# A change to a kernel

A Trainium2 kernel in raw Bass. Each change is traced through the code before it is run; then its result is given, and at the end why.

## The kernel

This version passes the check below. Parts that the changes do not touch are left out, as marked.

~~~python
import math
from contextlib import ExitStack
import numpy as np
import concourse.bass as bass
from concourse import mybir
from concourse.alu_op_type import AluOpType as ALU
F32 = mybir.dt.float32
F32R = mybir.dt.float32r
I32 = mybir.dt.int32
ACT = mybir.ActivationFunctionType
AX = mybir.AxisListType
P = 128
B, SEQ, D = 8, 256, 192
TPB = SEQ // P
NT = B * TPB
DA, DB = P, D - P
NQ, NL = 6, 3
NANG = NL * 2 * NQ
VOCAB = 8000
EPS = 1e-5
TWO_PI = 2.0 * math.pi
PI_SAFE = 3.1415925
ROUND = 1.5 * 2.0 ** 23
TWO_PI_HI = 6.28125
TWO_PI_LO = TWO_PI - TWO_PI_HI
EVW = 32
NBANK = 512
def angle(layer, rz, q0=0, n=NQ):
    at = (2 * layer + rz) * NQ + q0
    return slice(at, at + n)
class Chain:
    def __init__(self, eng, sem):
        self.eng, self.sem, self.n = eng, sem, 0
    def __call__(self, ins):
        self.n += 1
        ins.then_inc(self.sem, 1)
        self.eng.wait_ge(self.sem, self.n)
    def go(self, ins):
        self.n += 1
        ins.then_inc(self.sem, 1)
        return self.n
    def after(self, n):
        self.eng.wait_ge(self.sem, n)
def statistics_on_vector(eng, link, sem, buf, stage):
    H, st, mv, rstd, nmr = buf["H"], buf["st"], buf["mv"], buf["rstd"], buf["nmr"]
    for t in range(NT):
        n = link.go(eng.bn_stats(st[:, t, :], H[:, t, :]))
    for t in range(NT):
        link.after(n - NT + 1 + t)
        m = link.go(eng.bn_aggr(mv[:, t, :], st[:, t, :]))
    link.after(m)
    eng.tensor_scalar(rstd[:, :], mv[:, :, 1], EPS, None, ALU.add).then_inc(sem["var_ready"], 1)
    eng.wait_ge(sem["std_ready"], stage + 1)
    link(eng.reciprocal(rstd[:, :], rstd[:, :]))
    link(eng.scalar_tensor_tensor(nmr[:, :], mv[:, :, 0], -1.0, rstd[:, :], ALU.mult, ALU.mult))
def root_on_scalar(eng, sem, buf, stage):
    eng.wait_ge(sem["var_ready"], stage + 1)
    eng.activation(buf["rstd"][:, :], buf["rstd"][:, :], ACT.Sqrt).then_inc(sem["std_ready"], 1)
def five(eng, out, w, xa, xb, cols, stationary_is_weight):
    pairs = [(w[0], xa[:, 0, cols]), (w[1], xa[:, 0, cols]), (w[0], xa[:, 1, cols]), (w[2], xb[:, cols]), (w[3], xb[:, cols])]
    for n, (ww, xx) in enumerate(pairs):
        a, b = (ww, xx) if stationary_is_weight else (xx, ww)
        ins = eng.matmul(out, a, b, start=n == 0, stop=n == 4)
    return ins
def circuit_on_vector(eng, link, sem, buf):
# ... lines 66 to 68 left out
    R, ZM, XP, W, U, M = buf["R"], buf["ZM"], buf["XP"], buf["W"], buf["U"], buf["M"]
    E, PP, TZ, G, OZ, OX, evp = buf["E"], buf["PP"], buf["TZ"], buf["G"], buf["OZ"], buf["OX"], buf["evp"]
    def mul(o, a, b):
        link(v.tensor_tensor(o, a, b, ALU.mult))
    def add(o, a, b):
        link(v.tensor_tensor(o, a, b, ALU.add))
    def neg(o, a):
        link(v.tensor_scalar(o, a, -1.0, None, ALU.mult))
    def wide(a, shape):
        return a.broadcast_to(shape)
    link(v.memset(W[:, :, :, :], 0.0))
# ... lines 80 to 89 left out
    link(v.scalar_tensor_tensor(red[:, 1, :, :], red[:, 0, :, :], -1.0, red[:, 0, :, :], ALU.mult, ALU.min))
    v.tensor_scalar(red[:, 1, :, :], red[:, 1, :, :], math.pi / 2, None, ALU.add).then_inc(sem["angles_ready"], 1)
    v.wait_ge(sem["trig_ready"], 2)
    mul(R[:, 0, :, :], sn[:, angle(0, 0), :], cs[:, angle(0, 1), :])
# ... lines 94 to 127 left out
    def contract(q, n):
        mul(M[:, 0:2, 0:n, :], W[:, 1::-1, 0:n, :], wide(rX[:, q, :].unsqueeze(1).unsqueeze(1), [P, 2, n, T16]))
        add(U[:, 3:0:-2, 0:n, :], W[:, 0:2, 0:n, :], M[:, 0:2, 0:n, :])
        mul(M[:, 0:2, 0:n, :], W[:, 2:4, 0:n, :], wide(R[:, 1:3, q, :].unsqueeze(2), [P, 2, n, T16]))
        mul(M[:, 2:4, 0:n, :], W[:, 2:4, 0:n, :], wide(R[:, 2:4, q, :].unsqueeze(2), [P, 2, n, T16]))
        add(U[:, 0:3:2, 0:n, :], M[:, 0:4:2, 0:n, :], M[:, 1:4:2, 0:n, :])
# ... lines 134 to 144 left out
    E_I, E_Z, E_X, E_Y = (E[:, i, :, :] for i in range(4))
    X4, Y4, I4, Z4, P1, T1 = 0, 1, 2, 3, 10, 11
    def dot(o, pairs, g=0):
        for n, (a, b) in enumerate(pairs):
            mul(o if n == 0 else G[:, g, :], a, b)
            if n:
                add(o, o, G[:, g, :])
# ... lines 152 to 188 left out
    CZ = G[:, 36:40, :]
# ... lines 190 to 246 left out
NH, HD, NC = 8, 24, 4
QD = HD // NC
NU = NC + 1
HG = 4
SROW = 3 * 32 + HD
BIAS_ROWS = 2
VBLK = 32
QSIGN = [[1, -1, -1, -1], [1, 1, -1, 1], [1, 1, 1, -1], [1, -1, 1, 1]]
VSIGN = [[1, 1, 1, 1], [1, -1, 1, -1], [1, -1, -1, 1], [1, 1, -1, -1]]
LSIGN = [[1, 1, 1, 1], [-1, 1, -1, 1], [-1, 1, 1, -1], [-1, -1, 1, 1]]
NQKV = 2 * NU * P + D
NMAX, NEXP = 3, 2
BANK_MAX, BANK_EXP, BANK_AV, BANK_MISC = 0, NMAX, NMAX + NEXP, 6
VSLOT = 4
LEAD_X, LEAD_U, LEAD_V = -12, -11, -6
LAG_MAX, LAG_EXP, LAG_AV = 8, 10, 11
LAG_PAIR, LAG_OT, LAG_PROJ = 13, 20, 22
STEPS = range(LEAD_X, NH * (B - 1) + LAG_PROJ + 1)
def head_at(s, lag):
    n = s - lag
    return (n // NH, n % NH) if 0 <= n < NH * B else None
# ... lines 268 to 287 left out
def misc_uses():
    return {item: n for n, item in enumerate(item for s in STEPS for item in misc_items(s))}
def wait_misc_done(eng, sem, n):
    eng.wait_ge(sem[f"misc_free{n % 2}"], n // 2 + 1)
# ... lines 292 to 294 left out
    QK, VS, PT, OTs, ident = buf["QK"], buf["VS"], buf["PT"], buf["OTs"], buf["ident"]
# ... lines 296 to 343 left out
        ins.then_inc(sem["misc_full"], 1)
    def scores_for_max(b, h, k):
        t, cp = k // 2, k % 2
        n = 4 * (NH * b + h) + k
        if n >= NMAX:
            eng.wait_ge(sem["mx_done"], n - NMAX + 1)
        for c in (2 * cp, 2 * cp + 1):
            ins = eng.matmul(ps[:, BANK_MAX + n % NMAX, SEQ * (c % 2):SEQ * (c % 2) + SEQ],
                             QK[0:SROW, b % 2, c, h, P * t:P * t + P], QK[0:SROW, b % 2, NC, h, :],
                             start=True, stop=True)
        ins.then_inc(sem["p1_full"], 1)
    def scores_for_exp(b, h, k):
        t, cp = k // 2, k % 2
        n = 4 * (NH * b + h) + k
        if n >= NEXP:
            eng.wait_ge(sem["exp_done"], n - NEXP + 1)
        eng.matmul(ps[:, BANK_EXP + n % NEXP, :], QK[0:SROW + BIAS_ROWS, b % 2, NC, h, P * t:P * t + P],
                   QK[0:SROW + BIAS_ROWS, b % 2, 2 * cp:2 * cp + 2, h, :], start=True, stop=True).then_inc(sem["p2_full"], 1)
# ... lines 362 to 374 left out
    eng.wait_ge(sem["wqkv_ready"], 1)
# ... lines 376 to 403 left out
    VS, PT, OTs, HL = buf["VS"], buf["PT"], buf["OTs"], buf["HL"]
# ... lines 405 to 408 left out
            eng.wait_ge(sem["misc_full"], n + 1)
        if kind == "x":
            if b:
                eng.wait_ge(sem["misc_full"], use[("v", b - 1)] + 1)
# ... lines 413 to 430 left out
    def exponentials(b, h, k):
        t, cp = k // 2, k % 2
        m = NH * b + h
        n = 4 * m + k
        eng.wait_ge(sem["p2_full"], n + 1)
        if m >= 2 and k == 0:
            eng.wait_ge(sem["av_full"], m - 1)
        eng.activation(PT[:, m % 2, t, 2 * cp:2 * cp + 2, :].rearrange("p c n -> p (c n)"), ps[:, BANK_EXP + n % NEXP, :],
                       ACT.Exp, scale=float(HD) ** -0.5).then_inc(sem["exp_done"], 1)
    def copy_out(b, h):
        n = NH * b + h
        eng.wait_ge(sem["av_full"], n + 1)
        if n >= 4:
            m = n - 4
            eng.wait_ge(sem["misc_full"], use[("pair", m // NH, m % NH // 2)] + 1)
        eng.activation(OTs[:, h % 4, :], ps[:, BANK_AV, 0:SEQ], ACT.Copy).then_inc(sem["av_out"], 1)
# ... lines 447 to 462 left out
def attention_on_vector(nc, eng, link, sem, buf, ps):
    use = misc_uses()
    H, HL = buf["H"], buf["HL"]
    hi_seen = [0]
    def hi(n=1):
        hi_seen[0] += n
        eng.wait_ge(sem["hi_ready"], hi_seen[0])
    def normalize(b):
        if b >= 2:
            eng.wait_ge(sem["misc_full"], use[("x", b - 2)] + 1)
        for t in range(TPB):
            k = TPB * b + t
            ins = eng.tensor_scalar(buf["xn"][:, b % 2, t, :], H[:, k, :], buf["rstd"][:, k:k + 1], buf["nmr"][:, k:k + 1],
                                    ALU.mult, ALU.add)
            if t < TPB - 1:
                link(ins)
            else:
                ins.then_inc(sem["xn_ready"], 1)
    def do_misc(item):
# ... lines 482 to 493 left out
        elif kind == "pair":
            k = item[2]
            eng.wait_ge(sem["misc_full"], n + 1)
            G = misc.rearrange("p (g e) -> p g e", e=8)
            link(eng.reciprocal(buf["rec"][:, :], G[:, 0:64:NC, QD]))
            link(eng.tensor_tensor(buf["rs"][:, :, :, :], buf["rec"][:, :].rearrange("p (k c) -> p k c", c=NC).unsqueeze(3).broadcast_to([P, 4, NC, NC]),
                                   buf["vsign"][:, :, :].unsqueeze(1).broadcast_to([P, 4, NC, NC]), ALU.mult))
            TM = buf["TM"]
            eng.tensor_tensor(TM[:, :, :, :, :].rearrange("p c k a e -> p k c a e"),
                              G[:, :, 0:QD].rearrange("p (k c a) e -> p k c a e", c=NC, a=NC),
                              buf["rs"][:, :, :, :].unsqueeze(4).broadcast_to([P, 4, NC, NC, QD]), ALU.mult).then_inc(free, 1)
            wait_misc_done(eng, sem, n)
            T0, T1, T2, T3 = (TM[:, c, :, :, :] for c in range(NC))
# ... lines 507 to 510 left out
            if b and k == 0:
                eng.wait_ge(sem["misc_full"], use[("ot", b - 1)] + 1)
            dst = buf["o"][:, :, 2 * HD * k:2 * HD * k + 2 * HD].rearrange("p t (h a e) -> p h t a e", h=2, a=NC)
            m = lambda a: a.rearrange("p (h t) a e -> p h t a e", h=2)
            eng.tensor_tensor(dst, m(T0), m(T3[:, :, ::-1, :]), ALU.add).then_inc(sem["o_ready"], 1)
            eng.wait_ge(sem["o_ready"], 4 * b + k + 1)
        elif kind == "max":
            eng.wait_ge(sem["misc_full"], n + 1)
            if b:
                eng.wait_ge(sem["nm_in"], 32 * b)
            M = NC * NH
            eng.tensor_scalar(buf["nm"][0:M, 0, :], misc[0:M, 0:SEQ], -1.0, None, ALU.mult).then_inc(sem["nm_ready"], 1)
            eng.wait_ge(sem["nm_ready"], b + 1)
            eng.scalar_tensor_tensor(buf["nm"][0:M, 1, :], misc[0:M, 0:SEQ], -1.0, buf["nm"][0:M, 0, :].bitcast(F32),
                                     ALU.mult, ALU.subtract).then_inc(free, 1)
        elif kind == "proj":
            eng.wait_ge(sem["misc_full"], n + 1)
            eng.wait_ge(sem["bp_added"], b + 1)
            dst = H[:, TPB * b:TPB * b + TPB, :]
            eng.tensor_tensor(dst, misc[:, 0:TPB * D].rearrange("p (t d) -> p t d", t=TPB), dst, ALU.add).then_inc(free, 1)
    def maximum(b, h, k):
        t, cp = k // 2, k % 2
        n = 4 * (NH * b + h) + k
        if b >= 2 and h == 0 and k == 0:
            eng.wait_ge(sem["misc_full"], use[("max", b - 2)] + 1)
        eng.wait_ge(sem["p1_full"], n + 1)
        eng.reduce_max(buf["mx"][:, b % 2, t, :].rearrange("p (c h) -> p c h", h=NH)[:, 2 * cp:2 * cp + 2, h],
                       ps[:, BANK_MAX + n % NMAX, :].rearrange("p (c n) -> p c n", c=2), AX.X).then_inc(sem["mx_done"], 1)
# ... lines 539 to 553 left out
def attention_on_sync(nc, eng, sem, buf):
    use = misc_uses()
    QK, HL, nm = buf["QK"], buf["HL"], buf["nm"]
    eng.wait_ge(sem["qk_clear"], 2)
    for s in STEPS:
        if ("max", (s - LAG_MAX) // NH) in misc_items(s):
# ... lines 560 to 562 left out
            if b >= 2:
                eng.wait_ge(sem["p2_full"], 4 * NH * (b - 1))
            for k in range(2):
                eng.dma_start(QK[SROW + k:SROW + k + 1, b % 2, 0:NC, :, :].bitcast(F32),
                              nm[0:NC * NH, k, :].bitcast(F32)).then_inc(sem["nm_in"], 16)
        n = s - LAG_EXP + 2 * NH - 1
        b, j = n // NH, n % NH // 2
# ... lines 570 to 573 left out
                eng.wait_ge(sem["p2_full"], 4 * (NH * (b - 2) + 2 * j + 2))
# ... lines 575 to 578 left out
GT = 4
NG = NT // GT
GW = GT * P
SPLIT = (True, False, True)
HI_BASE = (0, 2 * NG, 3 * NG)
def transposed_on_vector(eng, link, sem, buf, ps, k):
    H, xn = buf["H"], buf[f"xn{k}"]
    for t in range(NT):
        eng.tensor_scalar(xn[:, t, :], H[:, t, :], buf["rstd"][:, t:t + 1], buf["nmr"][:, t:t + 1],
                          ALU.mult, ALU.add).then_inc(sem["xt_xn"], 1)
    if SPLIT[k]:
        xa, xb = buf[f"xa{k}"], buf[f"xb{k}"]
        for g in range(NG):
            cols, bank = slice(GW * g, GW * g + GW), 2 * (g % 2)
            eng.wait_ge(sem["xt_hi"], HI_BASE[k] + 2 * (g + 1))
            eng.tensor_tensor(xa[:, 1, cols], ps[:, bank, :], xa[:, 0, cols].bitcast(F32), ALU.subtract).then_inc(sem["xt_lo"], 1)
            eng.tensor_tensor(xb[DB:P, cols], ps[0:DB, bank + 1, :], xb[0:DB, cols].bitcast(F32), ALU.subtract).then_inc(sem["xt_free"], 1)
def transposed_on_tensor(eng, sem, buf, ps, k):
    for g in range(NG):
        n, bank = NG * k + g, 2 * (g % 2)
        eng.wait_ge(sem["xt_xn"], NT * k + GT * (g + 1))
        if n >= 2:
            eng.wait_ge(sem["xt_free"], n - 1)
        for t in range(GT):
            eng.transpose(ps[:, bank, P * t:P * t + P], buf[f"xn{k}"][:, GT * g + t, 0:DA], buf["ident"][:, :])
        for t in range(GT):
            ins = eng.transpose(ps[0:DB, bank + 1, P * t:P * t + P], buf[f"xn{k}"][:, GT * g + t, DA:D], buf["ident"][:, :])
        ins.then_inc(sem["xt_full"], 1)
def transposed_on_scalar(eng, sem, buf, ps, k):
    for g in range(NG):
        cols, bank = slice(GW * g, GW * g + GW), 2 * (g % 2)
        eng.wait_ge(sem["xt_full"], NG * k + g + 1)
        if SPLIT[k]:
            eng.activation(buf[f"xa{k}"][:, 0, cols], ps[:, bank, :], ACT.Copy).then_inc(sem["xt_hi"], 1)
            eng.activation(buf[f"xb{k}"][0:DB, cols], ps[0:DB, bank + 1, :], ACT.Copy).then_inc(sem["xt_hi"], 1)
        else:
            eng.activation(buf["xtA"][:, cols], ps[:, bank, :], ACT.Copy).then_inc(sem["xt_hi"], 1)
            eng.activation(buf["xtB"][:, cols], ps[0:DB, bank + 1, :], ACT.Copy).then_inc(sem["xt_free"], 1)
def x_ready(eng, sem, k, g):
    eng.wait_ge(sem["xt_free"], NG * k + g + 1)
    eng.wait_ge(sem["xt_hi"], HI_BASE[k] + (2 if SPLIT[k] else 1) * (g + 1))
    if SPLIT[k]:
        eng.wait_ge(sem["xt_lo"], NG * (k // 2) + g + 1)
def load_runs(eng, dst, src, sem):
    eng.dma_start(dst[:, 0, :], src[0:DA, :]).then_inc(sem, 16)
    for half in range(2):
        eng.dma_start(dst[DB * half:DB * half + DB, 1, :], src[DA:D, :]).then_inc(sem, 16)
HF = 768
MF = HF // P
NCLS, NA = 6, 5
NCT = B * NCLS
LEFT = 3
def classes_of(atom):
    return slice(2 * atom, 2 * atom + 2) if atom < LEFT else slice(atom - LEFT, NCLS, 2)
def ffn0_on_sync(eng, sem, buf, io):
    wait_misc_done(eng, sem, len(misc_uses()) - 1)
    load_runs(eng, buf["w1f"], io["fc1"], sem["w1_in"])
    eng.dma_start(buf["b1"][:, :], io["fc1_b"]).then_inc(sem["b1_in"], 16)
    eng.dma_start(buf["w2"][:, :, :], io["fc2"].rearrange("(m p) d -> p m d", p=P)).then_inc(sem["w2_in"], 16)
    eng.dma_start(buf["gp"][0:NCT, :, :], io["gate_pair"]).then_inc(sem["gate_in"], 16)
    eng.dma_start(buf["bal"][0:NCT, :], io["balance"]).then_inc(sem["gate_in"], 16)
    eng.dma_start(buf["aob"][0:NCT, :, :], io["atom_out_b"]).then_inc(sem["aob_in"], 16)
    eng.dma_start(buf["ain"][:, :, 0, :], io["atom_in"][:, 0:DA, :].rearrange("a p h -> p a h")).then_inc(sem["ain_in"], 16)
    eng.dma_start(buf["ain"][0:DB + 1, :, 1, :], io["atom_in"][:, DA:D + 1, :].rearrange("a p h -> p a h")).then_inc(sem["ain_in"], 16)
    eng.dma_start(buf["aout"][:, :, :, :], io["atom_out"].rearrange("a (m p) d -> p a m d", p=P)).then_inc(sem["aout_in"], 16)
    eng.dma_start(buf["b2"][:, :], io["fc2_b"].partition_broadcast(P)).then_inc(sem["b2_in"], 16)
    for b in range(B):
        eng.dma_start(buf["hc"][NCLS * b:NCLS * b + NCLS, :], buf["H"][0:NCLS, TPB * b, :]).then_inc(sem["hc_in"], 16)
    for b in range(B):
        eng.wait_ge(sem["xt_xn"], TPB * b + 1)
        eng.dma_start(buf["xc"][NCLS * b:NCLS * b + NCLS, :], buf["xn0"][0:NCLS, TPB * b, :]).then_inc(sem["xc_in"], 16)
    eng.wait_ge(sem["cls_done"], 1)
    eng.wait_ge(sem["f0_add"], NT)
    for b in range(B):
        eng.dma_start(buf["H"][0:NCLS, TPB * b, :], buf["hc"][NCLS * b:NCLS * b + NCLS, :]).then_inc(sem["h2_in"], 16)
def ffn0_on_gpsimd(eng, link, sem, buf):
    W, wf = buf["w1"], buf["w1f"]
    eng.wait_ge(sem["w1_in"], 48)
    link(eng.tensor_copy(W[:, 0:4:2, :], wf[:, :, :]))
    eng.tensor_tensor(W[:, 1:4:2, :], wf[:, :, :], W[:, 0:4:2, :].bitcast(F32), ALU.subtract).then_inc(sem["w1_ready"], 1)
    eng.memset(buf["mh"][:, :, :, :], 0.0).then_inc(sem["mh_zero"], 1)
    eng.memset(buf["xct"][:, :, :], 1.0).then_inc(sem["xct_ones"], 1)
    eng.wait_ge(sem["b2_in"], 16)
    eng.wait_ge(sem["hc_in"], 16 * B)
    for t in range(0, NT, 2):
        eng.wait_ge(sem["xt_xn"], t + 2)
        tiles = buf["H"][:, t:t + 2, :]
        eng.tensor_tensor(tiles, tiles, buf["b2"][:, :].unsqueeze(1).broadcast_to([P, 2, D]), ALU.add).then_inc(sem["b2_added"], 1)
def ffn0_on_tensor(eng, sem, buf, ps):
    w1, w2, hid, mh, ident = buf["w1"], buf["w2"], buf["hid0"], buf["mh"], buf["ident"]
    xct = buf["xct"]
    transposed_on_tensor(eng, sem, buf, ps, 0)
    def hidden(g):
        x_ready(eng, sem, 0, g)
        for m in range(MF):
            n = MF * g + m
            if n >= 2:
                eng.wait_ge(sem["f0_act"], n - 1)
            five(eng, ps[:, 4 + n % 2, :], [w1[:, s, P * m:P * m + P] for s in range(4)], buf["xa0"], buf["xb0"],
                 slice(GW * g, GW * g + GW), True).then_inc(sem["f0_full"], 1)
    def down(g):
        eng.wait_ge(sem["f0_act"], MF * (g + 1))
        for t in range(GT):
            n = GT * g + t
            if n >= 2:
                eng.wait_ge(sem["f0_add"], n - 1)
            for m in range(MF):
                ins = eng.matmul(ps[:, 6 + n % 2, 0:D], hid[:, g % 2, m, P * t:P * t + P], w2[:, m, :],
                                 start=m == 0, stop=m == MF - 1)
            ins.then_inc(sem["f0_out"], 1)
# ... lines 689 to 692 left out
    eng.transpose(ps[:, 0, 0:NCT], buf["xc"][0:NCT, 0:DA], ident[0:NCT, 0:NCT])
    eng.transpose(ps[0:DB, 0, 64:64 + NCT], buf["xc"][0:NCT, DA:D], ident[0:NCT, 0:NCT]).then_inc(sem["xct_psum"], 1)
    hidden(1)
    eng.wait_ge(sem["xct_ready"], 2)
# ... lines 697 to 707 left out
    eng.wait_ge(sem["w2_in"], 16)
# ... lines 709 to 725 left out
    eng.activation(buf["gs"][0:NCT, 2:5], buf["gs"][0:NCT, 2:5], ACT.Sqrt).then_inc(sem["gate_root"], 1)
    eng.wait_ge(sem["gate_shift"], 1)
    eng.activation(buf["ge"][0:NCT, :], buf["gl"][0:NCT, :], ACT.Exp).then_inc(sem["gate_exp"], 1)
    eng.wait_ge(sem["b1_in"], 16)
    def gelus(g):
        for m in range(MF):
            n = MF * g + m
            eng.wait_ge(sem["f0_full"], n + 1)
            if g >= 2:
                eng.wait_ge(sem["f0_out"], GT * (g - 1))
            eng.activation(buf["hid0"][:, g % 2, m, :], ps[:, 4 + n % 2, :], ACT.Gelu, bias=buf["b1"][:, m:m + 1]).then_inc(sem["f0_act"], 1)
# ... lines 737 to 739 left out
    eng.activation(buf["xct"][:, 0, :], ps[:, 0, 0:NCT], ACT.Copy).then_inc(sem["xct_ready"], 1)
    eng.activation(buf["xct"][0:DB, 1, :], ps[0:DB, 0, 64:64 + NCT], ACT.Copy).then_inc(sem["xct_ready"], 1)
# ... lines 742 to 745 left out
        first, n = (2 * a, 2) if a < LEFT else (a - LEFT, 3)
# ... lines 747 to 754 left out
def ffn0_on_vector(eng, link, sem, buf, ps):
    wait_misc_done(eng, sem, len(misc_uses()) - 1)
    statistics_on_vector(eng, link, sem, buf, 1)
    transposed_on_vector(eng, link, sem, buf, ps, 0)
    xc, gp, gq, gs, gl, ge, gr = (buf[n] for n in ("xc", "gp", "gq", "gs", "gl", "ge", "gr"))
    C = slice(0, NCT)
# ... lines 761 to 764 left out
    link(eng.tensor_tensor(gq[C, 4, :], xc[C, :], xc[C, :], ALU.mult))
    eng.reduce_sum(gs[C, 0:5], gq[C, :, :], AX.X).then_inc(sem["gate_sq"], 1)
    eng.wait_ge(sem["gate_root"], 1)
    link(eng.tensor_scalar(gs[C, 2:5], gs[C, 2:5], 1e-12, None, ALU.max))
    link(eng.reciprocal(gs[C, 2:5], gs[C, 2:5]))
    link(eng.tensor_tensor(gl[C, :], gs[C, 0:2], gs[C, 2:4], ALU.mult))
    link(eng.scalar_tensor_tensor(gl[C, :], gl[C, :], gs[C, 4:5], buf["bal"][C, :], ALU.mult, ALU.add))
    link(eng.tensor_tensor(gr[C, 0:1], gl[C, 0:1], gl[C, 1:2], ALU.max))
    eng.tensor_scalar(gl[C, :], gl[C, :], gr[C, 0:1], None, ALU.subtract).then_inc(sem["gate_shift"], 1)
    eng.wait_ge(sem["gate_exp"], 1)
    link(eng.tensor_tensor(gr[C, 0:1], ge[C, 0:1], ge[C, 1:2], ALU.add))
# ... lines 776 to 781 left out
    def adds(g):
        for t in range(GT):
            n = GT * g + t
            eng.wait_ge(sem["f0_out"], n + 1)
            eng.wait_ge(sem["b2_added"], n // 2 + 1)
            eng.tensor_tensor(buf["H"][:, n, :], ps[:, 6 + n % 2, 0:D], buf["H"][:, n, :], ALU.add).then_inc(sem["f0_add"], 1)
    adds(0)
    adds(1)
    eng.wait_ge(sem["cand_full"], 1)
    eng.wait_ge(sem["aob_in"], 16)
    eng.wait_ge(sem["hc_in"], 16 * B)
    cand = buf["cand"]
    link(eng.tensor_tensor(cand[C, :, :], ps[C, 3, 0:2 * D].rearrange("p (r d) -> p r d", r=2), buf["aob"][C, :, :], ALU.add))
    link(eng.scalar_tensor_tensor(buf["hc"][C, :], cand[C, 0, :], gr[C, 0:1], buf["hc"][C, :], ALU.mult, ALU.add))
    eng.scalar_tensor_tensor(buf["hc"][C, :], cand[C, 1, :], gr[C, 1:2], buf["hc"][C, :], ALU.mult, ALU.add).then_inc(sem["cls_done"], 1)
    adds(2)
    adds(3)
SCW = 3 * P
def attn1_on_tensor(eng, sem, buf, ps):
    A, Bm, xn, ident = buf["xtA"], buf["xtB"], buf["xn1"], buf["ident"]
    transposed_on_tensor(eng, sem, buf, ps, 1)
    def scores(b):
        x_ready(eng, sem, 1, b // 2)
        if b >= 2:
            eng.wait_ge(sem["a1_masked"], b - 1)
        for t, (at, w) in enumerate(((0, P), (P, 2 * P))):
            rows, cols = slice(SEQ * b + P * t, SEQ * b + P * t + P), slice(SEQ * b, SEQ * b + w)
            out = ps[:, 4 + b % 2, at:at + w]
            eng.matmul(out, A[:, rows], A[:, cols], start=True, stop=False)
            ins = eng.matmul(out, Bm[:, rows], Bm[:, cols], start=False, stop=True)
        ins.then_inc(sem["a1_scores"], 1)
    scores(0)
    for b in range(B):
# ... lines 815 to 823 left out
        if b:
            eng.wait_ge(sem["a1_add"], 2 * b)
        pt = buf["pt1"][:, b % 2, :]
        eng.matmul(ps[:, 7, 0:D], pt[:, 0:P], xn[:, TPB * b, :], start=True, stop=True)
# ... lines 828 to 838 left out
        eng.wait_ge(sem["a1_pt_psum"], b + 1)
        if b >= 2:
            eng.wait_ge(sem["a1_av"], b - 1)
        eng.activation(buf["pt1"][:, b % 2, :], ps[:, 6, 0:SCW], ACT.Copy).then_inc(sem["a1_pt"], 1)
def attn1_on_vector(eng, link, sem, buf, ps):
    eng.wait_ge(sem["h2_in"], 16 * B)
    statistics_on_vector(eng, link, sem, buf, 2)
    transposed_on_vector(eng, link, sem, buf, ps, 1)
    eng.wait_ge(sem["mask_ready"], 2)
    def mask(b):
        eng.wait_ge(sem["a1_scores"], b + 1)
        if b >= 2:
            eng.wait_ge(sem["a1_exp"], 2 * (b - 1))
        eng.scalar_tensor_tensor(buf["sc1"][:, b % 2, :], ps[:, 4 + b % 2, 0:SCW], float(D) ** -0.5, buf["mask"][:, :],
                                 ALU.mult, ALU.add).then_inc(sem["a1_masked"], 1)
        eng.wait_ge(sem["a1_masked"], b + 1)
        link(eng.reduce_max(buf["m1"][:, b % 2, 0:1], buf["sc1"][:, b % 2, 0:P], AX.X))
        link(eng.reduce_max(buf["m1"][:, b % 2, 1:2], buf["sc1"][:, b % 2, P:SCW], AX.X))
        eng.tensor_scalar(buf["m1"][:, b % 2, :], buf["m1"][:, b % 2, :], -1.0, None, ALU.mult).then_inc(sem["a1_shift"], 1)
    mask(0)
    for b in range(B):
        if b + 1 < B:
            mask(b + 1)
        eng.wait_ge(sem["a1_exp"], 2 * (b + 1))
        if b:
            eng.wait_ge(sem["a1_add"], TPB * b)
        link(eng.reciprocal(buf["rec1"][:, :], buf["sum1"][:, b % 2, :]))
        eng.wait_ge(sem["a1_av"], b + 1)
        for t in range(TPB):
            h = buf["H"][:, TPB * b + t, :]
            eng.scalar_tensor_tensor(h, ps[:, 7, D * t:D * t + D], buf["rec1"][:, t:t + 1], h, ALU.mult, ALU.add).then_inc(sem["a1_add"], 1)
NE, TOPK = 8, 2
HE, HS = D, HF
HALL = NE * HE + HS
MR, MA = NE * HE // P, HALL // P
RW = NE + 2
LOROW = 32
NGATE = NE + 1
WC = HF // 2
NWC = 2 * HALL // WC
def ffn1_on_sync(eng, sem, buf, io):
    eng.wait_ge(sem["h2_in"], 16 * B)
    eng.dma_start(buf["wd"][:, :, :], io["w_down"].rearrange("(m p) d -> p m d", p=P)).then_inc(sem["wd_in"], 16)
    eng.dma_start(buf["sgb"][:, :], io["sg_b"].partition_broadcast(P)).then_inc(sem["sgb_in"], 16)
    load_runs(eng, buf["wrf"], io["router"], sem["wr_in"])
    for n in range(NWC):
        if n >= 2:
            eng.wait_ge(sem["wgu_ready"], n - 1)
        load_runs(eng, buf["wgf"][:, n % 2, :, :], io["w_gate_up"][:, WC * n:WC * n + WC], sem[f"wgu_in{n % 2}"])
def ffn1_on_gpsimd(eng, link, sem, buf, io):
    eng.wait_ge(sem["h2_in"], 16 * B)
    eng.dma_start(buf["sel"][0:2 * LOROW, :, :], io["select"]).then_inc(sem["sel_in"], 16)
    eng.memset(buf["mask"][:, :], 0.0).then_inc(sem["mask_zero"], 1)
    eng.wait_ge(sem["mask_zero"], 1)
    for k in (0, 2):
        tile = buf["mask"][:, P * k:P * k + P]
        eng.affine_select(out=tile, in_=tile, compare_op=ALU.is_ge, fill=-1e9, base=0, pattern=[[-1, P]],
                          channel_multiplier=1).then_inc(sem["mask_ready"], 1)
    eng.memset(buf["gt"][:, :].bitcast(F32), 0.0).then_inc(sem["gt_zero"], 1)
    eng.wait_ge(sem["wr_in"], 48)
    link(eng.tensor_copy(buf["wr"][:, 0:4:2, :], buf["wrf"][:, :, :]))
    eng.tensor_tensor(buf["wr"][:, 1:4:2, :], buf["wrf"][:, :, :], buf["wr"][:, 0:4:2, :].bitcast(F32), ALU.subtract).then_inc(sem["wr_ready"], 1)
    for n in range(NWC):
        eng.wait_ge(sem[f"wgu_in{n % 2}"], 48 * (n // 2 + 1))
        cols, wf, W = slice(WC * n, WC * n + WC), buf["wgf"][:, n % 2, :, :], buf["wgu"]
        link(eng.tensor_copy(W[:, 0:4:2, cols], wf))
        eng.tensor_tensor(W[:, 1:4:2, cols], wf, W[:, 0:4:2, cols].bitcast(F32), ALU.subtract).then_inc(sem["wgu_ready"], 1)
    for g in range(NG):
        for m in range(MA):
            n = MA * g + m
            eng.wait_ge(sem["f1_prod"], n + 1)
            eng.wait_ge(sem["f1_gb"], gb_count(g, m))
            if g:
                eng.wait_ge(sem["f1_out"], GT * g)
            gb = buf["gb"][:, m % 2, :] if m < MR else buf["gbs"][:, :]
            eng.tensor_tensor(buf["hid1"][:, m, :], buf["prod"][:, n % 2, :], gb, ALU.mult).then_inc(sem["f1_hid"], 1)
def gb_count(g, m):
    return (MR + 1) * g + min(m, MR) + 1
def ffn1_on_tensor(eng, sem, buf, ps):
    W, wd, hid, ident = buf["wgu"], buf["wd"], buf["hid1"], buf["ident"]
# ... lines 919 to 925 left out
    def gate_up(g, m):
        n = MA * g + m
        cols = slice(GW * g, GW * g + GW)
        if n >= 2:
            eng.wait_ge(sem["f1_silu"], n - 1)
        five(eng, ps[:, n % 2, :], [W[:, s, P * m:P * m + P] for s in range(4)], buf["xa2"], buf["xb2"], cols, True)\
            .then_inc(sem["f1_gate"], 1)
        if n >= 2:
            eng.wait_ge(sem["f1_prod"], n - 1)
        five(eng, ps[:, 2 + n % 2, :], [W[:, s, HALL + P * m:HALL + P * m + P] for s in range(4)], buf["xa2"], buf["xb2"], cols, True)\
            .then_inc(sem["f1_up"], 1)
    def spread(g, m):
        k = (MR + 1) * g + m
        if k >= 2:
            eng.wait_ge(sem["f1_gb"], k - 1)
        eng.matmul(ps[:, 4 + k % 2, :], buf["sel"][0:2 * LOROW, m, :], buf["gt"][0:2 * LOROW, GW * g:GW * g + GW],
                   start=True, stop=True).then_inc(sem["f1_spread"], 1)
    def down(g):
        for t in range(GT):
            n = GT * g + t
            if n >= 2:
                eng.wait_ge(sem["f1_add"], n - 1)
            eng.wait_ge(sem["f1_hid"], MA * (g + 1))
            for m in range(MA):
                ins = eng.matmul(ps[:, 6 + n % 2, 0:D], hid[:, m, P * t:P * t + P], wd[:, m, :], start=m == 0, stop=m == MA - 1)
            ins.then_inc(sem["f1_out"], 1)
    eng.wait_ge(sem["wd_in"], 16)
# ... lines 953 to 997 left out
def ffn1_on_vector(eng, link, sem, buf, ps):
# ... lines 999 to 1003 left out
    R = ps[:, 4, 0:NT * RW].rearrange("p (t r) -> p t r", r=RW)
# ... lines 1005 to 1024 left out
    def product(n):
        eng.wait_ge(sem["f1_up"], n + 1)
        eng.wait_ge(sem["f1_silu"], n + 1)
        if n >= 2:
            eng.wait_ge(sem["f1_hid"], n - 1)
        eng.tensor_tensor(buf["prod"][:, n % 2, :], ps[:, 2 + n % 2, :], buf["sg"][:, n % 2, :], ALU.mult).then_inc(sem["f1_prod"], 1)
# ... lines 1031 to 1043 left out
SEMS = ["ids_in", "theta_in", "angles_ready", "trig_ready", "ev_ready", "ident_zero", "ident_ready", "pw_zero", "pw_in",
# ... lines 1045 to 1056 left out
def embedding_on_tensor(eng, sem, buf, ps):
# ... lines 1058 to 1064 left out
    for c in range(4):
        eng.wait_ge(sem["evt_ready"], c + 1)
        for k in range(2):
            if c >= 2:
                eng.wait_ge(sem["h_ready"], 2 * c + k - 3)
            eng.matmul(ps[:, 1 + (2 * c + k) % 4, 0:2 * D], evt[:, c, :],
                       pw[:, 2 * k:2 * k + 2, :].rearrange("p t d -> p (t d)"), start=True, stop=True).then_inc(sem["emb_psum"], 1)
def embedding_on_scalar(eng, sem, buf, ps):
    eng.wait_ge(sem["angles_ready"], 1)
    eng.activation(buf["sn"][:, :, :], buf["red"][:, 0, :, :], ACT.Sin).then_inc(sem["trig_ready"], 1)
    eng.activation(buf["cs"][:, :, :], buf["red"][:, 1, :, :], ACT.Sin).then_inc(sem["trig_ready"], 1)
    for c in range(4):
        eng.wait_ge(sem["evt_psum"], 4)
        eng.activation(buf["evt"][:, c, :], ps[:, 0, P * c:P * c + P], ACT.Copy).then_inc(sem["evt_ready"], 1)
    for i in range(8):
        eng.wait_ge(sem["emb_psum"], i + 1)
        eng.activation(buf["H"][:, 2 * i:2 * i + 2, :].rearrange("p t d -> p (t d)"), ps[:, 1 + i % 4, 0:2 * D],
                       ACT.Copy).then_inc(sem["h_ready"], 1)
def program(nc, io, out):
    ctx = ExitStack()
    with ctx:
        def alloc(scope, buf, name, shape, dt=F32):
            buf[name] = scope.enter_context(nc.sbuf_tensor(name, shape, dt))
        sem = {n: ctx.enter_context(nc.semaphore(n)) for n in SEMS}
        buf = {}
        for name, shape, dt in (("H", [P, NT, D], F32), ("ident", [P, P], F32), ("st", [P, NT, 6], F32),
                                ("mv", [P, NT, 2], F32), ("rstd", [P, NT], F32), ("nmr", [P, NT], F32),
                                ):
            alloc(ctx, buf, name, shape, dt)
        first = ctx.enter_context(ExitStack())
        for name, shape, dt in (("wqkv", [P, 4, NQKV], F32R), ("wp", [P, 2, D], F32), ("wps", [P, 2, D], F32),
                                ("bp", [P, D], F32), ("vsign", [P, NC, NC], F32)):
            alloc(first, buf, name, shape, dt)
        with ExitStack() as scope:
            for name, shape in (("theta", [P, NT, NANG]), ("red", [P, 2, NANG, NT]), ("sn", [P, NANG, NT]),
                                ("cs", [P, NANG, NT]), ("R", [P, 5, NQ, NT]), ("ZM", [P, 4, NQ, NT]),
                                ("XP", [P, 4, NQ, NT]), ("W", [P, 4, 12, NT]), ("U", [P, 4, 12, NT]),
                                ("M", [P, 4, 12, NT]), ("E", [P, 4, 12, NT]), ("PP", [P, 3, 4, NT]),
                                ("TZ", [P, 4, NT]), ("G", [P, 48, NT]), ("OZ", [P, NQ, NT]), ("OX", [P, NQ, NT]),
                                ("evp", [P, NT, EVW]), ("evt", [P, 4, P]), ("pw", [P, 4, D]),
                                ("wf", [P, 2, NQKV]), ("wsg", [P, 2, NQKV])):
                alloc(scope, buf, name, shape)
            alloc(scope, buf, "ids", [P, NT], I32)
        with ExitStack() as scope:
            for name, shape, dt in (("QK", [P, 2, NU, NH, SEQ], F32R), ("HL", [P, 2, 2, NU, 2, SEQ], F32R),
                                    ("VS", [P, VSLOT, TPB, NH, NC, VBLK // NC], F32), ("PT", [P, 2, TPB, NC, SEQ], F32),
                                    ("OTs", [P, 4, SEQ], F32), ("o", [P, TPB, D], F32), ("ot", [P, 2 * SEQ], F32),
                                    ("TM", [P, NC, 4, NC, QD], F32), ("rec", [P, 16], F32), ("rs", [P, 4, NC, NC], F32),
                                    ("nm", [P, 2, SEQ], F32R), ("mx", [P, 2, TPB, NC * NH], F32),
                                    ("xn", [P, 2, TPB, D], F32), ("xa", [P, 2, SEQ], F32R), ("xb", [P, SEQ], F32R)):
                alloc(scope, buf, name, shape, dt)
        first.close()
        with ExitStack() as scope:
            for name, shape, dt in (("xn0", [P, NT, D], F32), ("xa0", [P, 2, NT * P], F32R), ("xb0", [P, NT * P], F32R),
                                    ("w1f", [P, 2, HF], F32), ("w1", [P, 4, HF], F32R), ("b1", [P, MF], F32),
                                    ("w2", [P, MF, D], F32), ("b2", [P, D], F32), ("hid0", [P, 2, MF, GW], F32),
                                    ("gp", [P, 2, D], F32), ("bal", [P, 2], F32), ("aob", [P, 2, D], F32),
                                    ("ain", [P, NA, 2, HF], F32), ("aout", [P, NA, MF, D], F32), ("hc", [P, D], F32),
                                    ("xc", [P, D], F32), ("xct", [P, 2, NCT], F32), ("mh", [P, NA, MF, NCT], F32),
                                    ("gq", [P, 5, D], F32), ("gs", [P, 5], F32), ("gl", [P, 2], F32), ("ge", [P, 2], F32),
                                    ("gr", [P, 3], F32), ("cand", [P, 2, D], F32)):
                alloc(scope, buf, name, shape, dt)
        for name, shape, dt in (("wgu", [P, 4, 2 * HALL], F32R), ("wd", [P, MA, D], F32), ("sel", [P, MR + 1, P], F32R),
                                ("wgf", [P, 2, 2, WC], F32), ("wrf", [P, 2, RW], F32), ("wr", [P, 4, RW], F32R),
                                ("sgb", [P, 1], F32), ("mask", [P, SCW], F32), ("gt", [P, NT * P], F32R)):
            alloc(ctx, buf, name, shape, dt)
        with ExitStack() as scope:
            for name, shape, dt in (("xn1", [P, NT, D], F32), ("xtA", [P, NT * P], F32), ("xtB", [DB, NT * P], F32),
# ... lines 1133 to 1143 left out
        ps = ctx.enter_context(nc.psum_tensor("ps", [P, 8, NBANK], F32))
        block = ctx.enter_context(nc.Block())
        @block.sync
        def _(eng):
# ... lines 1148 to 1152 left out
            for dst, name in ((buf["wp"], "wp"), (buf["wps"], "wp_sign")):
                eng.dma_start(dst[:, 0, :], io[name][0:DA, :]).then_inc(sem["wp_in"], 16)
                eng.dma_start(dst[0:DB, 1, :], io[name][DA:D, :]).then_inc(sem["wp_in"], 16)
            eng.dma_start(buf["bp"][:, :], io["bp"].partition_broadcast(P)).then_inc(sem["bp_in"], 16)
            eng.dma_start(buf["vsign"][:, :, :], io["vsign"].partition_broadcast(P)).then_inc(sem["vsign_in"], 16)
            eng.wait_ge(sem["pw_zero"], 1)
            for j in range(4):
# ... lines 1160 to 1164 left out
            eng.dma_start(out.rearrange("a (h p) d -> p (a h) d", p=P), buf["H"][:, :, :]).then_inc(sem["out_sent"], 16)
            eng.wait_ge(sem["out_sent"], 16)
        @block.gpsimd
        def _(eng):
# ... lines 1169 to 1180 left out
            link(eng.tensor_tensor(wf[:, :, :], wf[:, :, :], buf["wsg"][:, :, :], ALU.mult))
            link(eng.tensor_copy(W[:, 0:4:2, :], wf[:, :, :]))
            eng.tensor_tensor(W[:, 1:4:2, :], wf[:, :, :], W[:, 0:4:2, :].bitcast(F32), ALU.subtract).then_inc(sem["wqkv_ready"], 1)
            eng.wait_ge(sem["wp_in"], 64)
            link(eng.tensor_tensor(buf["wp"][:, 0, :], buf["wp"][:, 0, :], buf["wps"][:, 0, :], ALU.mult))
            eng.tensor_tensor(buf["wp"][0:DB, 1, :], buf["wp"][0:DB, 1, :], buf["wps"][0:DB, 1, :], ALU.mult).then_inc(sem["wp_ready"], 1)
            eng.wait_ge(sem["wqkv_ready"], 1)
            eng.wait_ge(sem["h_ready"], 8)
            for s in range(2):
                link(eng.memset(buf["QK"][:, s, :, :, :].rearrange("p u h n -> p (u h n)").bitcast(F32), 0.0))
                eng.memset(buf["QK"][96:P, s, NC, :, :].rearrange("p h n -> p (h n)").bitcast(F32), 1.0).then_inc(sem["qk_clear"], 1)
                eng.wait_ge(sem["qk_clear"], s + 1)
            VS = buf["VS"][:, :, :, :, :, :].rearrange("p s t h a e -> p (s t h a) e")
            link(eng.memset(VS, 0.0))
# ... lines 1195 to 1197 left out
            for b in range(B):
                eng.wait_ge(sem["xn_ready"], b + 1)
                tiles = buf["H"][:, TPB * b:TPB * b + TPB, :]
                eng.tensor_tensor(tiles, tiles, buf["bp"][:, :].unsqueeze(1).broadcast_to([P, TPB, D]), ALU.add).then_inc(sem["bp_added"], 1)
            ffn0_on_gpsimd(eng, link, sem, buf)
            ffn1_on_gpsimd(eng, link, sem, buf, io)
        @block.scalar
        def _(eng):
            embedding_on_scalar(eng, sem, buf, ps)
            root_on_scalar(eng, sem, buf, 0)
            eng.wait_ge(sem["vs_clear"], 1)
            attention_on_scalar(nc, eng, sem, buf, ps)
            root_on_scalar(eng, sem, buf, 1)
            ffn0_on_scalar(eng, sem, buf, ps)
            root_on_scalar(eng, sem, buf, 2)
            attn1_on_scalar(eng, sem, buf, ps)
            root_on_scalar(eng, sem, buf, 3)
            ffn1_on_scalar(eng, sem, buf, ps)
        @block.vector
        def _(eng):
            link = Chain(eng, sem["dve_step"])
            circuit_on_vector(eng, link, sem, buf)
            eng.wait_ge(sem["h_ready"], 8)
            statistics_on_vector(eng, link, sem, buf, 0)
            eng.wait_ge(sem["vsign_in"], 16)
            attention_on_vector(nc, eng, link, sem, buf, ps)
            ffn0_on_vector(eng, link, sem, buf, ps)
            attn1_on_vector(eng, link, sem, buf, ps)
            eng.wait_ge(sem["a1_add"], NT)
            ffn1_on_vector(eng, link, sem, buf, ps)
        @block.tensor
        def _(eng):
            embedding_on_tensor(eng, sem, buf, ps)
            eng.wait_ge(sem["h_ready"], 8)
            attention_on_tensor(nc, eng, sem, buf, ps)
            ffn0_on_tensor(eng, sem, buf, ps)
            attn1_on_tensor(eng, sem, buf, ps)
            ffn1_on_tensor(eng, sem, buf, ps)
def quaternion_layout(parts):
    return np.concatenate([np.concatenate([parts[r ^ c] for c in range(NC)], 1) for r in range(NC)], 0)
# ... lines 1238 to 1282 left out
def kernel(**inputs):
    import concourse.bacc as _bacc
    from concourse import mybir as _mybir
    from concourse.bass_utils import run_bass_kernel_spmd as _run
    arrays = arrange(inputs)
    nc = _bacc.Bacc("TRN2", target_bir_lowering=False, num_devices=1)
    io = {n: nc.dram_tensor("in_" + n, a.shape, _mybir.dt.from_np(a.dtype), kind="ExternalInput").ap() for n, a in arrays.items()}
    o = nc.dram_tensor("out0", (B, SEQ, D), _mybir.dt.float32, kind="ExternalOutput").ap()
    program(nc, io, o)
    r = _run(nc, [{"in_" + n: a for n, a in arrays.items()}], core_ids=[0])
    return r.results[0]["out0"]
~~~

## The check

Each version is built for the chip and then run in the instruction-level simulator with its race detector on. The run must end, and the outputs must be finite and agree with the reference within bounds. A version can fail by a data race, a semaphore race, a deadlock, NaN or inf, wrong values, a read of memory that it has not written, or a refusal by the build. The simulator fills memory that was never written with NaN and refuses most reads of bytes that still belong to an earlier tile.

## Change 1, to the kernel above

~~~diff
--- before.py
+++ after.py
@@ -41,14 +41,15 @@
         return self.n
     def after(self, n):
         self.eng.wait_ge(self.sem, n)
+def moments(eng, link, buf, tiles):
+    for t in tiles:
+        n = link.go(eng.bn_stats(buf["st"][:, t, :], buf["H"][:, t, :]))
+    for i, t in enumerate(tiles):
+        link.after(n - len(tiles) + 1 + i)
+        m = link.go(eng.bn_aggr(buf["mv"][:, t, :], buf["st"][:, t, :]))
+    link.after(m)
 def statistics_on_vector(eng, link, sem, buf, stage):
-    H, st, mv, rstd, nmr = buf["H"], buf["st"], buf["mv"], buf["rstd"], buf["nmr"]
-    for t in range(NT):
-        n = link.go(eng.bn_stats(st[:, t, :], H[:, t, :]))
-    for t in range(NT):
-        link.after(n - NT + 1 + t)
-        m = link.go(eng.bn_aggr(mv[:, t, :], st[:, t, :]))
-    link.after(m)
+    mv, rstd, nmr = buf["mv"], buf["rstd"], buf["nmr"]
     eng.tensor_scalar(rstd[:, :], mv[:, :, 1], EPS, None, ALU.add).then_inc(sem["var_ready"], 1)
     eng.wait_ge(sem["std_ready"], stage + 1)
     link(eng.reciprocal(rstd[:, :], rstd[:, :]))
@@ -528,6 +529,8 @@
             eng.wait_ge(sem["bp_added"], b + 1)
             dst = H[:, TPB * b:TPB * b + TPB, :]
             eng.tensor_tensor(dst, misc[:, 0:TPB * D].rearrange("p (t d) -> p t d", t=TPB), dst, ALU.add).then_inc(free, 1)
+            wait_misc_done(eng, sem, n)
+            moments(eng, link, buf, range(TPB * b, TPB * b + TPB))
     def maximum(b, h, k):
         t, cp = k // 2, k % 2
         n = 4 * (NH * b + h) + k
@@ -631,31 +634,35 @@
 def classes_of(atom):
     return slice(2 * atom, 2 * atom + 2) if atom < LEFT else slice(atom - LEFT, NCLS, 2)
 def ffn0_on_sync(eng, sem, buf, io):
-    wait_misc_done(eng, sem, len(misc_uses()) - 1)
+    eng.wait_ge(sem["misc_full"], misc_uses()[("v", B - 1)] + 1)
     load_runs(eng, buf["w1f"], io["fc1"], sem["w1_in"])
+    eng.dma_start(buf["w2"][:, :, :], io["fc2"].rearrange("(m p) d -> p m d", p=P)).then_inc(sem["w2_in"], 16)
+    eng.wait_ge(sem["p2_full"], 4 * NH * (B - 1))
     eng.dma_start(buf["b1"][:, :], io["fc1_b"]).then_inc(sem["b1_in"], 16)
-    eng.dma_start(buf["w2"][:, :, :], io["fc2"].rearrange("(m p) d -> p m d", p=P)).then_inc(sem["w2_in"], 16)
+    eng.dma_start(buf["b2"][:, :], io["fc2_b"].partition_broadcast(P)).then_inc(sem["b2_in"], 16)
     eng.dma_start(buf["gp"][0:NCT, :, :], io["gate_pair"]).then_inc(sem["gate_in"], 16)
     eng.dma_start(buf["bal"][0:NCT, :], io["balance"]).then_inc(sem["gate_in"], 16)
     eng.dma_start(buf["aob"][0:NCT, :, :], io["atom_out_b"]).then_inc(sem["aob_in"], 16)
     eng.dma_start(buf["ain"][:, :, 0, :], io["atom_in"][:, 0:DA, :].rearrange("a p h -> p a h")).then_inc(sem["ain_in"], 16)
     eng.dma_start(buf["ain"][0:DB + 1, :, 1, :], io["atom_in"][:, DA:D + 1, :].rearrange("a p h -> p a h")).then_inc(sem["ain_in"], 16)
+    eng.wait_ge(sem["p2_full"], 4 * NH * B)
     eng.dma_start(buf["aout"][:, :, :, :], io["atom_out"].rearrange("a (m p) d -> p a m d", p=P)).then_inc(sem["aout_in"], 16)
-    eng.dma_start(buf["b2"][:, :], io["fc2_b"].partition_broadcast(P)).then_inc(sem["b2_in"], 16)
+    wait_misc_done(eng, sem, len(misc_uses()) - 1)
     for b in range(B):
         eng.dma_start(buf["hc"][NCLS * b:NCLS * b + NCLS, :], buf["H"][0:NCLS, TPB * b, :]).then_inc(sem["hc_in"], 16)
     for b in range(B):
         eng.wait_ge(sem["xt_xn"], TPB * b + 1)
         eng.dma_start(buf["xc"][NCLS * b:NCLS * b + NCLS, :], buf["xn0"][0:NCLS, TPB * b, :]).then_inc(sem["xc_in"], 16)
     eng.wait_ge(sem["cls_done"], 1)
-    eng.wait_ge(sem["f0_add"], NT)
     for b in range(B):
+        eng.wait_ge(sem["f0_add"], TPB * b + 1)
         eng.dma_start(buf["H"][0:NCLS, TPB * b, :], buf["hc"][NCLS * b:NCLS * b + NCLS, :]).then_inc(sem["h2_in"], 16)
 def ffn0_on_gpsimd(eng, link, sem, buf):
     W, wf = buf["w1"], buf["w1f"]
     eng.wait_ge(sem["w1_in"], 48)
     link(eng.tensor_copy(W[:, 0:4:2, :], wf[:, :, :]))
     eng.tensor_tensor(W[:, 1:4:2, :], wf[:, :, :], W[:, 0:4:2, :].bitcast(F32), ALU.subtract).then_inc(sem["w1_ready"], 1)
+    wait_misc_done(eng, sem, len(misc_uses()) - 1)
     eng.memset(buf["mh"][:, :, :, :], 0.0).then_inc(sem["mh_zero"], 1)
     eng.memset(buf["xct"][:, :, :], 1.0).then_inc(sem["xct_ones"], 1)
     eng.wait_ge(sem["b2_in"], 16)
@@ -785,6 +792,9 @@
             eng.wait_ge(sem["f0_out"], n + 1)
             eng.wait_ge(sem["b2_added"], n // 2 + 1)
             eng.tensor_tensor(buf["H"][:, n, :], ps[:, 6 + n % 2, 0:D], buf["H"][:, n, :], ALU.add).then_inc(sem["f0_add"], 1)
+            if n % TPB:
+                eng.wait_ge(sem["f0_add"], n + 1)
+                moments(eng, link, buf, [n])
     adds(0)
     adds(1)
     eng.wait_ge(sem["cand_full"], 1)
@@ -842,6 +852,7 @@
         eng.activation(buf["pt1"][:, b % 2, :], ps[:, 6, 0:SCW], ACT.Copy).then_inc(sem["a1_pt"], 1)
 def attn1_on_vector(eng, link, sem, buf, ps):
     eng.wait_ge(sem["h2_in"], 16 * B)
+    moments(eng, link, buf, range(0, NT, TPB))
     statistics_on_vector(eng, link, sem, buf, 2)
     transposed_on_vector(eng, link, sem, buf, ps, 1)
     eng.wait_ge(sem["mask_ready"], 2)
@@ -867,6 +878,8 @@
         for t in range(TPB):
             h = buf["H"][:, TPB * b + t, :]
             eng.scalar_tensor_tensor(h, ps[:, 7, D * t:D * t + D], buf["rec1"][:, t:t + 1], h, ALU.mult, ALU.add).then_inc(sem["a1_add"], 1)
+        eng.wait_ge(sem["a1_add"], TPB * (b + 1))
+        moments(eng, link, buf, range(TPB * b, TPB * b + TPB))
 NE, TOPK = 8, 2
 HE, HS = D, HF
 HALL = NE * HE + HS
@@ -877,6 +890,7 @@
 WC = HF // 2
 NWC = 2 * HALL // WC
 def ffn1_on_sync(eng, sem, buf, io):
+    eng.wait_ge(sem["f0_add"], NT)
     eng.wait_ge(sem["h2_in"], 16 * B)
     eng.dma_start(buf["wd"][:, :, :], io["w_down"].rearrange("(m p) d -> p m d", p=P)).then_inc(sem["wd_in"], 16)
     eng.dma_start(buf["sgb"][:, :], io["sg_b"].partition_broadcast(P)).then_inc(sem["sgb_in"], 16)
@@ -886,6 +900,7 @@
             eng.wait_ge(sem["wgu_ready"], n - 1)
         load_runs(eng, buf["wgf"][:, n % 2, :, :], io["w_gate_up"][:, WC * n:WC * n + WC], sem[f"wgu_in{n % 2}"])
 def ffn1_on_gpsimd(eng, link, sem, buf, io):
+    eng.wait_ge(sem["f0_add"], NT)
     eng.wait_ge(sem["h2_in"], 16 * B)
     eng.dma_start(buf["sel"][0:2 * LOROW, :, :], io["select"]).then_inc(sem["sel_in"], 16)
     eng.memset(buf["mask"][:, :], 0.0).then_inc(sem["mask_zero"], 1)
@@ -1092,7 +1107,8 @@
                                 ):
             alloc(ctx, buf, name, shape, dt)
         first = ctx.enter_context(ExitStack())
-        for name, shape, dt in (("wqkv", [P, 4, NQKV], F32R), ("wp", [P, 2, D], F32), ("wps", [P, 2, D], F32),
+        for name, shape, dt in (("QK", [P, 2, NU, NH, SEQ], F32R), ("VS", [P, VSLOT, TPB, NH, NC, VBLK // NC], F32),
+                                ("wqkv", [P, 4, NQKV], F32R), ("wp", [P, 2, D], F32), ("wps", [P, 2, D], F32),
                                 ("bp", [P, D], F32), ("vsign", [P, NC, NC], F32)):
             alloc(first, buf, name, shape, dt)
         with ExitStack() as scope:
@@ -1106,8 +1122,7 @@
                 alloc(scope, buf, name, shape)
             alloc(scope, buf, "ids", [P, NT], I32)
         with ExitStack() as scope:
-            for name, shape, dt in (("QK", [P, 2, NU, NH, SEQ], F32R), ("HL", [P, 2, 2, NU, 2, SEQ], F32R),
-                                    ("VS", [P, VSLOT, TPB, NH, NC, VBLK // NC], F32), ("PT", [P, 2, TPB, NC, SEQ], F32),
+            for name, shape, dt in (("HL", [P, 2, 2, NU, 2, SEQ], F32R), ("PT", [P, 2, TPB, NC, SEQ], F32),
                                     ("OTs", [P, 4, SEQ], F32), ("o", [P, TPB, D], F32), ("ot", [P, 2 * SEQ], F32),
                                     ("TM", [P, NC, 4, NC, QD], F32), ("rec", [P, 16], F32), ("rs", [P, 4, NC, NC], F32),
                                     ("nm", [P, 2, SEQ], F32R), ("mx", [P, 2, TPB, NC * NH], F32),
@@ -1115,15 +1130,22 @@
                 alloc(scope, buf, name, shape, dt)
         first.close()
         with ExitStack() as scope:
-            for name, shape, dt in (("xn0", [P, NT, D], F32), ("xa0", [P, 2, NT * P], F32R), ("xb0", [P, NT * P], F32R),
-                                    ("w1f", [P, 2, HF], F32), ("w1", [P, 4, HF], F32R), ("b1", [P, MF], F32),
-                                    ("w2", [P, MF, D], F32), ("b2", [P, D], F32), ("hid0", [P, 2, MF, GW], F32),
-                                    ("gp", [P, 2, D], F32), ("bal", [P, 2], F32), ("aob", [P, 2, D], F32),
-                                    ("ain", [P, NA, 2, HF], F32), ("aout", [P, NA, MF, D], F32), ("hc", [P, D], F32),
-                                    ("xc", [P, D], F32), ("xct", [P, 2, NCT], F32), ("mh", [P, NA, MF, NCT], F32),
-                                    ("gq", [P, 5, D], F32), ("gs", [P, 5], F32), ("gl", [P, 2], F32), ("ge", [P, 2], F32),
-                                    ("gr", [P, 3], F32), ("cand", [P, 2, D], F32)):
-                alloc(scope, buf, name, shape, dt)
+            for place, size, group in (
+                    ("first operand stack", NU * NH * SEQ,
+                     (("ain", [P, NA, 2, HF], F32), ("b1", [P, MF], F32), ("b2", [P, D], F32), ("bal", [P, 2], F32),
+                      ("gp", [P, 2, D], F32), ("aob", [P, 2, D], F32))),
+                    ("second operand stack and values", NU * NH * SEQ + VSLOT * TPB * NH * VBLK,
+                     (("aout", [P, NA, MF, D], F32), ("hid0", [P, 2, MF, GW], F32))),
+                    ("weights", 4 * NQKV, (("w1f", [P, 2, HF], F32), ("w1", [P, 4, HF], F32R), ("w2", [P, MF, D], F32))),
+                    ("the others", None,
+                     (("xn0", [P, NT, D], F32), ("xa0", [P, 2, NT * P], F32R), ("xb0", [P, NT * P], F32R), ("hc", [P, D], F32),
+                      ("xc", [P, D], F32), ("xct", [P, 2, NCT], F32), ("mh", [P, NA, MF, NCT], F32), ("gq", [P, 5, D], F32),
+                      ("gs", [P, 5], F32), ("gl", [P, 2], F32), ("ge", [P, 2], F32), ("gr", [P, 3], F32), ("cand", [P, 2, D], F32)))):
+                for name, shape, dt in group:
+                    alloc(scope, buf, name, shape, dt)
+                if size:
+                    rest = size - sum(math.prod(shape[1:]) for _, shape, _ in group)
+                    alloc(scope, buf, "behind " + place, [P, rest])
         for name, shape, dt in (("wgu", [P, 4, 2 * HALL], F32R), ("wd", [P, MA, D], F32), ("sel", [P, MR + 1, P], F32R),
                                 ("wgf", [P, 2, 2, WC], F32), ("wrf", [P, 2, RW], F32), ("wr", [P, 4, RW], F32R),
                                 ("sgb", [P, 1], F32), ("mask", [P, SCW], F32), ("gt", [P, NT * P], F32R)):
@@ -1184,8 +1206,6 @@
             eng.wait_ge(sem["wp_in"], 64)
             link(eng.tensor_tensor(buf["wp"][:, 0, :], buf["wp"][:, 0, :], buf["wps"][:, 0, :], ALU.mult))
             eng.tensor_tensor(buf["wp"][0:DB, 1, :], buf["wp"][0:DB, 1, :], buf["wps"][0:DB, 1, :], ALU.mult).then_inc(sem["wp_ready"], 1)
-            eng.wait_ge(sem["wqkv_ready"], 1)
-            eng.wait_ge(sem["h_ready"], 8)
             for s in range(2):
                 link(eng.memset(buf["QK"][:, s, :, :, :].rearrange("p u h n -> p (u h n)").bitcast(F32), 0.0))
                 eng.memset(buf["QK"][96:P, s, NC, :, :].rearrange("p h n -> p (h n)").bitcast(F32), 1.0).then_inc(sem["qk_clear"], 1)
@@ -1218,6 +1238,7 @@
             link = Chain(eng, sem["dve_step"])
             circuit_on_vector(eng, link, sem, buf)
             eng.wait_ge(sem["h_ready"], 8)
+            moments(eng, link, buf, range(NT))
             statistics_on_vector(eng, link, sem, buf, 0)
             eng.wait_ge(sem["vsign_in"], 16)
             attention_on_vector(nc, eng, link, sem, buf, ps)
~~~

### Trace

1. Hunks in order.
 - `moments` is split out of `statistics_on_vector` (H, st, mv, `dve_step`).
 - The proj item gains `wait_misc_done` and `moments` for two tiles.
 - `ffn0_on_sync`: loads are reordered behind `misc_full` and `p2_full`; the write-back of H waits for `f0_add` per block.
 - `ffn0_on_gpsimd`: a misc wait before the `mh` memset.
 - `adds`: `moments` for odd n. `attn1_on_vector`: even tiles first, then pairs after each block.
 - `ffn1_on_sync` and `ffn1_on_gpsimd`: `f0_add` NT.
 - QK and VS move into `first`; the FFN0 buffers are laid out in groups with filler.
 - Gpsimd loses the `wqkv_ready` and `h_ready` waits.
 - The vector block calls `moments` for stage 0.

2. Chain arithmetic. For `range(2b, 2b+2)` the two bn_stats take counts c+1 and c+2, so n = c+2. `link.after(n - 2 + 1 + i)` waits c+1, then c+2, and `link.after(m)` waits for the last aggregate. For `[n]` it waits n itself. For 16 tiles it waits n-15 up to n, as before. Each aggregate sees its own statistics.

3. Does every stage have all 16 rows of mv for the current H? Stage 0: `range(NT)` after `h_ready` 8. Stage 1: proj items b = 0..7 give tiles 0..15. Stage 2: odd tiles come from `adds`, even ones from `range(0, NT, TPB)` after `h2_in` 128. Stage 3: `attn1_on_vector` gives 2b and 2b+1 for b = 0..7. The call for stage 3 lies in the left-out start of `ffn1_on_vector`. Is mv overwritten while an older stage reads it? The two mv readers finish at `var_ready`/`std_ready` and at the linked nmr; `normalize` and `transposed_on_vector` read only rstd and nmr. Nothing is lost.

4. The proj read of H. The add ends with `.then_inc(free, 1)`, then `wait_misc_done(eng, sem, n)` waits `misc_free{n%2}` for n//2+1. The pair item uses the same two steps. The line defining `free` is left out; this pairing shows it. The increment is already issued on this engine ahead of the wait, so no cycle arises. The Trainium skill's VectorE page says the drain alone does not make a same-engine read safe; this wait and the `f0_add` and `a1_add` waits (n+1; 2(b+1)) supply the semaphore.

5. Space, bytes per partition. Base: 12288+512+384+128+64+64 = 13440. `first`: QK 81920, VS 8192, wqkv 23552, wp and wps 3072, bp 768, vsign 64, total 117568, ending at 131008. Embedding scope: 64448, ending at 195456. Attention scope: HL 40960, PT 16384, OTs 4096, o 1536, ot 2048, TM 1536, rec and rs 320, nm 2048, mx 512, xn 3072, xa and xb 3072, total 75584, ending at 206592. That is the old peak too, about 6,200 below the limit of about 208 KiB of the SBUF page.

6. FFN0 layout. Group 1: 7680+6+192+2+384+384 = 8648 of 10240 elements, filler 1592. Group 2: 5760+6144 = 11904 of 12288, filler 384. Group 3: 1536+3072+1152 = 5760 of 5888, filler 128. All fillers are positive. Could rounding of `b1` (24 bytes) or `bal` (8 bytes) shift later groups? Only upward by some tens of bytes, and the fillers of 1536 and 512 bytes absorb that. So w1f, w1, w2 lie in old wqkv, `aout` in QK slot 1, `ain` and the small ones in QK slot 0. The last group starts at about 127104 (wp) and ends near 177072.

7. Early w1f and w2. Sync waits `misc_full` for `use[("v", 7)] + 1`. Is v(7) the last reader of wqkv? `misc_items` is left out; but scalar refills xa for x(b) after `use[("v", b - 1)] + 1`, so v is the last reader of xa, hence of the product with wqkv. TensorE matmuls complete in program order by the Trainium skill's TensorE page, so the count covers earlier ones. Gpsimd writes w1 after `w1_in` 48, which follows that wait; its own old wqkv write reached the tensor engine by `wqkv_ready`.

8. Slot 0. `p2_full` 4*8*7 = 224 means exp scores of b = 0..6. Slot 0 is last used by b = 6; its max scores come at lag 0 against 10, earlier on the same in-order engine. The ones into slot 0 (DMA of HL and nm rows) were needed by those scores; the tensor waits for them are left out. Slot 1: 4*8*8 = 256 covers b = 7 before `aout`. No FFN0 sync load precedes a DMA attention still needs, since `attention_on_sync` is already issued.

9. `hid0` overlaps slot 1 and VS (11904 elements against QK's 10240). Scalar writes it after `f0_full`, issued by TensorE after all attention values were multiplied. That also orders VS readers. Closed by `eng.wait_ge(sem["f0_full"], n + 1)`.

10. Last group over wp, bp, HL and the head of PT. xn0 is written by vector after `wait_misc_done` of the last item, which follows `misc_full` of that item and `bp_added` 8. `mh` starts at 165888, inside HL (131008 to 171968); gpsimd memsets it, and the new `wait_misc_done` stands before it. `hc` at 163968 is filled by sync after the same wait. `gq` touches PT, by vector, after all exponentials were consumed.

11. Removed gpsimd waits. They guarded QK over embedding memory; now QK and VS occupy 13440 to 103552, and nothing of embedding lies there. Did `vs_clear` or `qk_clear` carry `wqkv_ready` to others? HL and PT overlay wf (171840 to 183616) and wsg. Scalar writes them only after `misc_full` or `p2_full`, and TensorE has its own `eng.wait_ge(sem["wqkv_ready"], 1)` ahead of the steps. xn begins at 200448, past the embedding end 195456, so `normalize` meets nothing. Lines 1195 to 1197 are left out; whether they touch another buffer is not visible.

12. Write-back of H. For b the DMA waits `f0_add` 2b+1, so tile 2b is added: b=0 at 1, b=4 at 9, b=7 at 15. Vector reads only odd tiles in `adds`, so no DMA row is read. The add itself followed `b2_added` b+1, and gpsimd began those after `hc_in` 128, so the older hc read and the b2 write are complete. `h2_in` is waited only at its full 128.

13. `h2_in` no longer implies `f0_add` 16. Users: sync and gpsimd of ffn1 now wait `f0_add` NT, which covers w2, hid0, w1 readers through `f0_out`. Vector waits 16 at tile 15. Its next xn1 write overlays w2 and xn0, both finished. Scalar and tensor of attn1 start from `xt_xn` and `xt_full`, behind vector. wgu over ain and aout follows `cand_full` through vector's `f0_add`.

14. Weighing. No fault was found in the printed lines. The riskiest new access is the load of `ain` into QK slot 0 while b = 7 still computes; `eng.wait_ge(sem["p2_full"], 4 * NH * (B - 1))` closes it. The remaining doubt is the left-out item order and gpsimd lines, where a data race would be the likeliest failure. The forecast is a pass.

Verdict before the run: it passes the check (chance of passing: 84 in 100).

### Result

The version passed the check.

## Why change 1 passed

A near version failed with a data race:

~~~text
RaceCondition: Single-core race (core 0)
WRITE(wd) without proper synchronization with prior op READ(hid0) which is PE instruction #2347, but this WRITE is only synchronized with PE instructions through #2346. The current op is SDMA packets on HWDGE queue of SP (qSPDynamicHW) engines 0,1,2,3,4,5,6,7,8,9,10,11,12,13,14,15 (#261 on engine 0).
Prior Instruction I-8243 :  PE Matmult wait:S[f0_add]>=14 out=[dt.float32@ps_set+3584:[[4096, 128], [1, 192]]] in=[dt.float32@w2_set:[[1152, 128], [1, 192]], dt.float32@hid0_set+3456:[[6144, 128], [1, 128]]] start_tensor_calc=True stop_tensor_calc=False tile_size=(128, 128) tile_position=(0, 0) 
[cut]
~~~

From that version to this one:

~~~diff
--- before.py
+++ after.py
@@ -891,4 +891,5 @@
 NWC = 2 * HALL // WC
 def ffn1_on_sync(eng, sem, buf, io):
+    eng.wait_ge(sem["f0_add"], NT)
     eng.wait_ge(sem["h2_in"], 16 * B)
     eng.dma_start(buf["wd"][:, :, :], io["w_down"].rearrange("(m p) d -> p m d", p=P)).then_inc(sem["wd_in"], 16)
@@ -900,4 +901,5 @@
         load_runs(eng, buf["wgf"][:, n % 2, :, :], io["w_gate_up"][:, WC * n:WC * n + WC], sem[f"wgu_in{n % 2}"])
 def ffn1_on_gpsimd(eng, link, sem, buf, io):
+    eng.wait_ge(sem["f0_add"], NT)
     eng.wait_ge(sem["h2_in"], 16 * B)
     eng.dma_start(buf["sel"][0:2 * LOROW, :, :], io["select"]).then_inc(sem["sel_in"], 16)
~~~

The weak place is the early write-back of `H`. The earlier kernel had `eng.wait_ge(sem["f0_add"], NT)` before that loop, so `h2_in` at 16 * B also meant that every FFN0 down product was finished. The change waits per block, `TPB * b + 1`, which for b = 7 is 15. `h2_in` can then reach 128 while tile 15 is still in `down`.

By the printed sizes `hid0` lies at bytes 77440 to 102016 per partition. `wd` lies at 87168 to 100992, wholly inside it.

The near version lacks the added `f0_add` waits. Its message names the matmul that waits `S[f0_add]>=14`, which is n = 15. Output offset 3584 is bank 7, and `hid0` offset 3456 is 3072 + 384 elements: slot 1, t = 3, m = 0. The `wd` load is ordered only through #2346, the end of tile 14.

`eng.wait_ge(sem["f0_add"], NT)` closes it: the sixteenth add follows `f0_out` 16, hence all the matmuls. The gpsimd copy guards `sel`, which starts at 100992 and overlaps `hid0`. No run shows that pair alone (not run).

The deciding rule, that a write to bytes that another engine has read needs a wait covering that engine's last read, comes from the message and the code.

On a chip. No chip run of this version is shown, and a pass in the simulator leaves that open.

The trace in hindsight. The forecast was right. Step 13 decided it: it saw that `h2_in` no longer implies `f0_add` 16, and that both ffn1 queues wait for NT. The recounted space, layout and semaphore numbers hold. One sentence of step 12 is false as worded: `adds` reads every tile of `H` in its `tensor_tensor`, and only the added `moments` are limited to odd tiles. The step's conclusion stands, since each write-back waits for the add of its own even tile. Step 13 lists `wgu` over `ain` and `aout` but leaves out its end inside `hid0`; the same NT wait covers that. Steps 7, 8 and 11 rest partly on left-out lines: the item order, the tensor waits and gpsimd lines. Step 3 leaves stage 3's call unseen. The pass settles those doubts for the simulator only. Step 14 ranked the `ain` load as riskiest, whereas the near run failed at `wd` over `hid0`.

To carry over. When a wait for all tiles is loosened to a wait per block, list every later wait that inherited the full count through a downstream semaphore, and check the last tile's readers against the buffers that reuse their bytes.
